# A change to a kernel

A Trainium2 kernel in Tile for eight cores. Each change is traced through the code before it is run; then its result is given, and at the end why.

## The inputs

From the reference program:

~~~python
kernel_name = 'mk_seq_postln_d1_jaxref_r8_22d9c9'
_drawn_inputs = setup_float32
def setup_float32(seed: int=0):
    np.random.seed(seed)
    _w = jnp.asarray
    def _L0_attn_setup():
        import jax, jax.numpy as jnp
        import numpy as np
        B, S, E, H, Dh = (2, 256, 128, 16, 64)
        key = jax.random.key(0)
        ks = jax.random.split(key, 8)
        w = 0.02
        return {'x': jax.random.normal(ks[0], (B, S, E), jnp.float32), 'Wq': jax.random.normal(ks[1], (H, Dh, E), jnp.float32) * w, 'bq': jax.random.normal(ks[2], (H, Dh), jnp.float32) * w, 'Wk': jax.random.normal(ks[3], (H, Dh, E), jnp.float32) * w, 'bk': jax.random.normal(ks[4], (H, Dh), jnp.float32) * w, 'Wv': jax.random.normal(ks[5], (H, Dh, E), jnp.float32) * w, 'bv': jax.random.normal(ks[6], (H, Dh), jnp.float32) * w, 'proj': jax.random.normal(ks[7], (H * Dh, E), jnp.float32) * w}
    _L0_attn_in = _L0_attn_setup()
    def _L0_ffn_setup():
        import jax, jax.numpy as jnp
        import numpy as np
        B, S, H = (2, 128, 128)
        E, I = (16, 64)
        TOP_K = 2
        N_SHARED = 2
        SCALE = 1.0
        IS = I * N_SHARED
        key = jax.random.key(0)
        ks = jax.random.split(key, 8)
        sd = 0.02
        return {'hidden_states': jax.random.normal(ks[0], (B, S, H), jnp.float32), 'gate_w': jax.random.normal(ks[1], (E, H), jnp.float32) * sd, 'w_gate': jax.random.normal(ks[2], (E, H, I), jnp.float32) * sd, 'w_up': jax.random.normal(ks[3], (E, H, I), jnp.float32) * sd, 'w_down': jax.random.normal(ks[4], (E, I, H), jnp.float32) * sd, 'ws_gate': jax.random.normal(ks[5], (H, IS), jnp.float32) * sd, 'ws_up': jax.random.normal(ks[6], (H, IS), jnp.float32) * sd, 'ws_down': jax.random.normal(ks[7], (IS, H), jnp.float32) * sd}
    _L0_ffn_in = _L0_ffn_setup()
    _d = {'L0_attn_x': _L0_attn_in['x'], 'L0_attn_Wq': _L0_attn_in['Wq'], 'L0_attn_bq': _L0_attn_in['bq'], 'L0_attn_Wk': _L0_attn_in['Wk'], 'L0_attn_bk': _L0_attn_in['bk'], 'L0_attn_Wv': _L0_attn_in['Wv'], 'L0_attn_bv': _L0_attn_in['bv'], 'L0_attn_proj': _L0_attn_in['proj'], 'L0_ffn_gate_w': _L0_ffn_in['gate_w'], 'L0_ffn_w_gate': _L0_ffn_in['w_gate'], 'L0_ffn_w_up': _L0_ffn_in['w_up'], 'L0_ffn_w_down': _L0_ffn_in['w_down'], 'L0_ffn_ws_gate': _L0_ffn_in['ws_gate'], 'L0_ffn_ws_up': _L0_ffn_in['ws_up'], 'L0_ffn_ws_down': _L0_ffn_in['ws_down']}
    _x0 = _d['L0_attn_x']
    _d['L0_attn_x'] = jax.random.normal(jax.random.fold_in(jax.random.key(0), 1), (4, 1024, 128), dtype=_x0.dtype)
    del _x0
    return _d
def setup_float32(seed=0):
    import zlib
    import numpy as np
    out = dict(_drawn_inputs(seed))
    spreads = {}
    factors = {'L0_attn_Wq': 8.0,
     'L0_attn_bq': 8.0,
     'L0_attn_Wk': 8.0,
     'L0_attn_bk': 8.0,
     'L0_attn_Wv': 8.0,
     'L0_attn_bv': 8.0,
     'L0_attn_proj': 8.0,
     'L0_ffn_gate_w': 8.0,
     'L0_ffn_w_gate': 8.0,
     'L0_ffn_w_up': 8.0,
     'L0_ffn_w_down': 8.0,
     'L0_ffn_ws_gate': 8.0,
     'L0_ffn_ws_up': 8.0,
     'L0_ffn_ws_down': 8.0}
    for name, (base, spread) in spreads.items():
        noise = np.random.default_rng([zlib.crc32(name.encode()), seed]).standard_normal(out[name].shape)
        drawn = base * np.exp(spread * noise) if base else spread * noise
        out[name] = jnp.asarray(drawn.astype(out[name].dtype))
    for name, factor in factors.items():
        out[name] = (out[name] * factor).astype(out[name].dtype)
    return out
def setup_inputs():
    return {k: jnp.asarray(v).astype(jnp.bfloat16) for k, v in setup_float32(0).items()}
~~~

## The kernel

This version passes the check below.

~~~python
import numpy as np
import concourse.bass as bass
import concourse.tile as tile
from concourse import mybir
F32 = mybir.dt.float32
BF = mybir.dt.bfloat16
ALU = mybir.AluOpType
ACTF = mybir.ActivationFunctionType
def input_shard_spec():
    return {
        "L0_attn_x": (("core_a", "core_b"), None, None),
        "L0_attn_Wq": ("hbm", None, None),
        "L0_attn_Wk": ("hbm", None, None),
        "L0_attn_Wv": ("hbm", None, None),
        "L0_attn_bq": ("hbm", None),
        "L0_attn_bv": ("hbm", None),
    }
def kernel(tc, ins, outs):
    nc = tc.nc
    out = outs[0]
    x = ins["L0_attn_x"]
    sel_np = np.zeros((128, 9, 128), np.float32)
    for c in range(8):
        sel_np[2 * c, c, 0:64] = 1.0
        sel_np[2 * c + 1, c, 64:128] = 1.0
    sel_np[16, 8, :] = 1.0
    sel_dr = nc.inline_tensor(sel_np, name="sel_c")
    with (
        tc.tile_pool(name="const", bufs=1) as cp,
        tc.tile_pool(name="work", bufs=2) as wp,
        tc.tile_pool(name="pp", bufs=6) as pp,
        tc.psum_pool(name="ps_s", bufs=2) as ps_s,
        tc.psum_pool(name="ps_o", bufs=2) as ps_o,
        tc.psum_pool(name="ps_m", bufs=2) as ps_m,
    ):
        x_sb = cp.tile([128, 8, 128], BF, name="x_sb")
        wq = cp.tile([64, 8, 128], BF, name="wq")
        wk = cp.tile([64, 8, 128], BF, name="wk")
        wv = cp.tile([128, 4, 128], BF, name="wv")
        bq = cp.tile([64, 8], BF, name="bq")
        bv = cp.tile([128, 4], BF, name="bv")
        ident_f = cp.tile([128, 128], F32, name="ident_f")
        ident = cp.tile([128, 128], BF, name="ident")
        xres = cp.tile([128, 4, 128], BF, name="xres")
        projd = cp.tile([128, 16, 128], BF, name="projd")
        gw = cp.tile([16, 128], BF, name="gw")
        wg = cp.tile([128, 9, 128], BF, name="wg")
        wu = cp.tile([128, 9, 128], BF, name="wu")
        wd = cp.tile([128, 9, 128], BF, name="wd")
        nc.gpsimd.memset(ident_f[:], 1.0)
        nc.gpsimd.affine_select(
            out=ident[:], in_=ident_f[:], pattern=[[-1, 128]], compare_op=ALU.is_equal,
            fill=0.0, base=0, channel_multiplier=1,
        )
        nc.sync.dma_start(out=x_sb[:], in_=x[0].rearrange("(k p) e -> p k e", p=128))
        nc.scalar.dma_start(out=wq[:], in_=ins["L0_attn_Wq"].rearrange("h d e -> d h e"))
        nc.scalar.dma_start(out=wk[:], in_=ins["L0_attn_Wk"].rearrange("h d e -> d h e"))
        nc.sync.dma_start(
            out=wv[:], in_=ins["L0_attn_Wv"].rearrange("(c two) d e -> (two d) c e", two=2)
        )
        nc.sync.dma_start(out=bq[:], in_=ins["L0_attn_bq"].rearrange("h d -> d h"))
        nc.sync.dma_start(
            out=bv[:], in_=ins["L0_attn_bv"].rearrange("(c two) d -> (two d) c", two=2)
        )
        pid = nc.sync.partition_id()
        hh = pid % 2
        nc.sync.dma_start(
            out=xres[:], in_=x[0][bass.ds(hh * 512, 512), :].rearrange("(k p) e -> p k e", p=128)
        )
        pr = ins["L0_attn_proj"].rearrange("(r d) e -> d r e", d=64)
        nc.sync.dma_start(out=projd[0:64], in_=pr)
        nc.sync.dma_start(out=projd[64:128], in_=pr)
        nc.sync.dma_start(out=gw[:], in_=ins["L0_ffn_gate_w"][:, :])
        for t, a, s in ((wg, "w_gate", "ws_gate"), (wu, "w_up", "ws_up")):
            nc.sync.dma_start(
                out=t[:, 0:8, :].rearrange("h c (e i) -> h (c e) i", e=2),
                in_=ins["L0_ffn_" + a].rearrange("e h i -> h e i"),
            )
            nc.sync.dma_start(out=t[:, 8, :], in_=ins["L0_ffn_" + s][:, :])
        nc.sync.dma_start(
            out=wd[:, 0:8, :],
            in_=ins["L0_ffn_w_down"].rearrange("(c two) i h -> (two i) c h", two=2),
        )
        nc.sync.dma_start(out=wd[:, 8, :], in_=ins["L0_ffn_ws_down"][:, :])
        xT = cp.tile([128, 1024], BF, name="xT")
        xt_ps = ps_m.tile([128, 1024], BF, tag="m", name="xt_ps")
        for k in range(8):
            nc.tensor.transpose(xt_ps[:, k * 128 : (k + 1) * 128], x_sb[:, k, :], ident[:])
        nc.vector.tensor_copy(xT[:, 0:512], xt_ps[:, 0:512])
        nc.scalar.copy(xT[:, 512:1024], xt_ps[:, 512:1024])
        A = cp.tile([128, 8, 128], BF, name="A")
        for half in range(2):
            a_ps = ps_m.tile([128, 4, 128], F32, tag="m", name="a_ps")
            for j in range(4):
                h = half * 4 + j
                nc.tensor.matmul(a_ps[:, j, :], wq[:, h, :], wk[:, h, :], start=True, stop=True)
            if half == 0:
                nc.vector.tensor_copy(A[:, 0:4, :], a_ps[:])
            else:
                nc.scalar.copy(A[:, 4:8, :], a_ps[:])
        gb = cp.tile([128, 8], F32, name="gb")
        gb_ps = ps_m.tile([128, 8], F32, tag="m", name="gb_ps")
        for h in range(8):
            nc.tensor.matmul(gb_ps[:, h : h + 1], wk[:, h, :], bq[:, h : h + 1], start=True, stop=True)
        nc.vector.tensor_copy(gb[:], gb_ps[:])
        wvT = cp.tile([128, 512], BF, name="wvT")
        wv_ps = ps_m.tile([128, 512], BF, tag="m", name="wv_ps")
        for c in range(4):
            nc.tensor.transpose(wv_ps[:, c * 128 : (c + 1) * 128], wv[:, c, :], ident[:])
        nc.vector.tensor_copy(wvT[:], wv_ps[:])
        gwT = cp.tile([128, 16], BF, name="gwT")
        V = cp.tile([128, 8, 8, 66], BF, name="V")
        nc.gpsimd.memset(V[:], 1.0)
        G = cp.tile([128, 8, 1024], BF, name="G")
        zT = cp.tile([128, 4, 16, 64], BF, name="zT")
        rl = cp.tile([128, 4, 8, 2], F32, name="rl")
        eps = cp.tile([128, 1], F32, name="eps")
        nc.gpsimd.memset(eps[:], -0.5)
        sel = cp.tile([128, 9, 128], BF, name="sel")
        nc.gpsimd.dma_start(out=sel[:], in_=sel_dr[:, :, :])
        ces = [cp.tile([128, 128], BF, name=f"ce{i}") for i in range(2)]
        for t in ces:
            nc.gpsimd.memset(t[:], 0.0)
            nc.gpsimd.memset(t[:, 16:17], 0.5)
        def do_G(h):
            for hf in range(2):
                g_ps = ps_m.tile([128, 512], F32, tag="m", name="g_ps")
                nc.tensor.matmul(
                    g_ps[:], A[:, h, :], xT[:, hf * 512 : (hf + 1) * 512], start=True, stop=True
                )
                nc.vector.tensor_scalar_add(
                    G[:, h, hf * 512 : (hf + 1) * 512], g_ps[:], gb[:, h : h + 1]
                )
        def do_V(kt):
            v_ps = ps_m.tile([128, 8, 64], F32, tag="m", name="v_ps")
            nc.tensor.matmul(v_ps[:], xT[:, kt * 128 : (kt + 1) * 128], wvT[:], start=True, stop=True)
            nc.vector.tensor_copy(V[:, kt, :, 0:64], v_ps[:])
        def layernorm_coef(src):
            st6 = wp.tile([128, 6], F32, name="st6")
            mv = wp.tile([128, 2], F32, name="mv")
            ve = wp.tile([128, 1], F32, name="ve")
            rstd = wp.tile([128, 1], F32, name="rstd")
            nc.vector.bn_stats(st6[:], src)
            nc.vector.bn_aggr(mv[:], st6[:])
            nc.vector.tensor_scalar_add(ve[:], mv[:, 1:2], 1e-5)
            nc.gpsimd.tensor_tensor(rstd[:], ve[:], eps[:], op=ALU.pow)
            return mv, rstd
        units = []
        blocks = [(st, kt) for st in range(8) for kt in range(st + 1)]
        for u in range(9):
            units.append(blocks[4 * u : 4 * u + 4])
        recv = [cp.tile([128, 8, 128], BF, name=f"recv{p}") for p in range(4)]
        outsb = [cp.tile([128, 128], BF, name=f"outsb{p}") for p in range(4)]
        def attention(p):
            ptiles = {}
            otile = {}
            def qk_exp(u):
                s_ps = ps_s.tile([128, 2, 512], F32, tag="s", name="s_ps")
                for j, (st, kt) in enumerate(units[u]):
                    for a in range(2):
                        nc.tensor.matmul(
                            s_ps[:, a, j * 128 : (j + 1) * 128],
                            xT[:, kt * 128 : (kt + 1) * 128],
                            G[:, 2 * p + a, st * 128 : (st + 1) * 128],
                            start=True, stop=True,
                        )
                pt = pp.tile([128, 2, 512], BF, tag="p", name="pt")
                nc.scalar.activation(pt[:], s_ps[:], ACTF.Exp, scale=0.125)
                for j, (st, kt) in enumerate(units[u]):
                    if st == kt:
                        sl = pt[:, :, j * 128 : (j + 1) * 128]
                        nc.gpsimd.affine_select(
                            out=sl, in_=sl, pattern=[[0, 2], [1, 128]], compare_op=ALU.is_ge,
                            fill=0.0, base=0, channel_multiplier=-1,
                        )
                ptiles[u] = pt
            def pv(u):
                pt = ptiles.pop(u)
                for j, (st, kt) in enumerate(units[u]):
                    if st % 2 == 0 and kt == 0:
                        otile[st // 2] = ps_o.tile([128, 2, 2, 65], F32, tag="o", name="o_ps")
                    o_ps = otile[st // 2]
                    for a in range(2):
                        nc.tensor.matmul(
                            o_ps[:, st % 2, a, :],
                            pt[:, a, j * 128 : (j + 1) * 128],
                            V[:, kt, 2 * p + a, 0:65],
                            start=(st % 2 == 0 and kt == 0 and a == 0),
                            stop=(st % 2 == 1 and kt == st and a == 1),
                            skip_group_check=True,
                        )
                    if st % 2 == 1 and kt == st:
                        finish(st // 2)
            def finish(q):
                o_ps = otile.pop(q)
                r = rl[:, p, 2 * q : 2 * q + 2, :]
                nc.vector.reciprocal(r, o_ps[:, :, :, 64])
                z = wp.tile([128, 2, 2, 64], BF, name="z")
                nc.vector.tensor_tensor(
                    z[:], o_ps[:, :, :, 0:64],
                    r.unsqueeze(3).to_broadcast([128, 2, 2, 64]), op=ALU.mult,
                )
                zt_ps = ps_m.tile([128, 256], BF, tag="m", name="zt_ps")
                for s in range(2):
                    nc.tensor.transpose(
                        zt_ps[:, s * 128 : (s + 1) * 128],
                        z[:, s, :, :].rearrange("p a d -> p (a d)"), ident[:],
                    )
                nc.vector.tensor_scalar(
                    zT[:, p, :, 16 * q : 16 * q + 16].rearrange("q r i -> q i r"),
                    zt_ps[:].rearrange("q (i r) -> q i r", r=16),
                    bv[:, p : p + 1], 0.125, op0=ALU.add, op1=ALU.mult,
                )
            qk_exp(0)
            for u in range(9):
                if u + 1 < 9:
                    qk_exp(u + 1)
                pv(u)
        def moe(p):
            hp = wp.tile([128, 128], F32, name="hp")
            for a in range(2):
                y_ps = ps_m.tile([128, 128], F32, tag="m", name="y_ps")
                sl = slice(64 * a, 64 * a + 64)
                for r in range(16):
                    nc.tensor.matmul(
                        y_ps[sl, :], zT[sl, p, r, :], projd[sl, r, :],
                        start=(r == 0), stop=(r == 15),
                    )
                nc.vector.tensor_tensor(hp[sl, :], y_ps[sl, :], xres[sl, p, :], op=ALU.add)
            mv, rstd = layernorm_coef(hp[:])
            h = wp.tile([128, 128], F32, name="h")
            hb = wp.tile([128, 128], BF, name="hb")
            nc.vector.tensor_scalar(hb[:], hp[:], mv[:, 0:1], rstd[:], op0=ALU.subtract, op1=ALU.mult)
            nc.vector.tensor_scalar(h[:], hp[:], mv[:, 0:1], rstd[:], op0=ALU.subtract, op1=ALU.mult)
            ht_ps = ps_m.tile([128, 128], BF, tag="m", name="ht_ps")
            nc.tensor.transpose(ht_ps[:], hb[:], ident[:])
            hT = wp.tile([128, 128], BF, name="hT")
            nc.vector.tensor_copy(hT[:], ht_ps[:])
            lg = ps_m.tile([128, 16], F32, tag="m", name="lg")
            nc.tensor.matmul(lg[:], hT[:], gwT[:], start=True, stop=True)
            m8 = wp.tile([128, 8], F32, name="m8")
            nc.vector.max(m8[:], lg[:])
            nm = wp.tile([128, 1], F32, name="nm")
            nc.vector.tensor_scalar_mul(nm[:], m8[:, 0:1], -1.0)
            ex = wp.tile([128, 16], F32, name="ex")
            ssum = wp.tile([128, 1], F32, name="ssum")
            nc.scalar.activation(ex[:], lg[:], ACTF.Exp, bias=nm[:], accum_out=ssum[:])
            msk = wp.tile([128, 16], F32, name="msk")
            nc.vector.scalar_tensor_tensor(
                msk[:], lg[:], m8[:, 1:2], ex[:], op0=ALU.is_ge, op1=ALU.mult
            )
            rs = wp.tile([128, 1], F32, name="rs")
            nc.vector.reciprocal(rs[:], ssum[:])
            ce = ces[p % 2]
            nc.vector.tensor_scalar(ce[:, 0:16], msk[:], rs[:], 0.5, op0=ALU.mult, op1=ALU.mult)
            ct_ps = ps_m.tile([128, 128], BF, tag="m", name="ct_ps")
            nc.tensor.transpose(ct_ps[:], ce[:], ident[:])
            cT = wp.tile([128, 128], BF, name="cT")
            nc.vector.tensor_copy(cT[:], ct_ps[:])
            m3 = wp.tile([128, 9, 128], BF, name="m3")
            for c3 in range(3):
                gp = ps_m.tile([128, 3, 128], F32, tag="m", name="gp")
                for j in range(3):
                    nc.tensor.matmul(gp[:, j, :], wg[:, 3 * c3 + j, :], hT[:], start=True, stop=True)
                up = ps_m.tile([128, 3, 128], F32, tag="m", name="up")
                for j in range(3):
                    nc.tensor.matmul(up[:, j, :], wu[:, 3 * c3 + j, :], hT[:], start=True, stop=True)
                th = wp.tile([128, 3, 128], BF, name="th")
                nc.scalar.activation(th[:], gp[:], ACTF.Tanh, scale=0.5)
                m1 = wp.tile([128, 3, 128], BF, name="m1")
                nc.vector.scalar_tensor_tensor(m1[:], th[:], 1.0, gp[:], op0=ALU.add, op1=ALU.mult)
                m2 = wp.tile([128, 3, 128], BF, name="m2")
                nc.vector.tensor_tensor(m2[:], m1[:], up[:], op=ALU.mult)
                cb = ps_m.tile([128, 3, 128], F32, tag="m", name="cb")
                for j in range(3):
                    c = 3 * c3 + j
                    nc.tensor.matmul(cb[:, j, :], sel[:, c, :], cT[:], start=True, stop=True)
                nc.vector.tensor_tensor(m3[:, 3 * c3 : 3 * c3 + 3, :], m2[:], cb[:], op=ALU.mult)
            f_ps = ps_m.tile([128, 128], F32, tag="m", name="f_ps")
            for c in range(9):
                nc.tensor.matmul(f_ps[:], m3[:, c, :], wd[:, c, :], start=(c == 0), stop=(c == 8))
            o2 = wp.tile([128, 128], F32, name="o2")
            nc.vector.tensor_tensor(o2[:], f_ps[:], h[:], op=ALU.add)
            mv2, rstd2 = layernorm_coef(o2[:])
            nc.vector.tensor_scalar(
                outsb[p][:], o2[:], mv2[:, 0:1], rstd2[:], op0=ALU.subtract, op1=ALU.mult
            )
        do_G(0)
        do_G(1)
        for kt in range(8):
            do_V(kt)
        gw_ps = ps_m.tile([128, 16], BF, tag="m", name="gw_ps")
        nc.tensor.transpose(gw_ps[:], gw[:], ident[0:16, 0:16])
        nc.vector.tensor_copy(gwT[:], gw_ps[:])
        def send(p):
            with tc.collective(
                replica_groups=[list(range(8))], shared_outs=[recv[p][:]], sems=1
            ) as cc:
                (rs_,) = cc.sems
                inc = cc.remote_dma_broadcast_einops(
                    recv[p][:], outsb[p][:], remote_sem=rs_, repeat="R p f -> S p R f"
                )
                cc.wait_inc(rs_, inc, acquire=[recv[p][:]])
            nc.sync.dma_start(
                out=out.rearrange("b s e -> (b s) e").rearrange("(r t q) e -> t q r e", r=8, t=4)[p],
                in_=recv[p][:],
            )
        for p in range(4):
            attention(p)
            if p + 1 < 4:
                do_G(2 * p + 2)
                do_G(2 * p + 3)
            moe(p)
            send(p)
~~~

## The check

Each version is built for the chip and then run in the instruction-level simulator with its race detector on. The run must end, and the outputs must be finite and agree with the reference within bounds. A version can fail by a data race, a semaphore race, a deadlock, NaN or inf, wrong values, a read of memory that it has not written, or a refusal by the build. The simulator fills memory that was never written with NaN and refuses most reads of bytes that still belong to an earlier tile. Tile gives a tile its slot at its first write; tiles of one tag take their slots in the order in which the code first writes them, while other ready work may be reordered; a deadlock over slots is found when the kernel is built.

## Change 1, to the kernel above

~~~diff
--- before.py
+++ after.py
@@ -21,17 +21,18 @@
     x = ins["L0_attn_x"]
     sel_np = np.zeros((128, 9, 128), np.float32)
     for c in range(8):
-        sel_np[2 * c, c, 0:64] = 1.0
-        sel_np[2 * c + 1, c, 64:128] = 1.0
+        sel_np[c, c, 0:64] = 1.0
+        sel_np[8 + c, c, 64:128] = 1.0
     sel_np[16, 8, :] = 1.0
     sel_dr = nc.inline_tensor(sel_np, name="sel_c")
     with (
         tc.tile_pool(name="const", bufs=1) as cp,
         tc.tile_pool(name="work", bufs=2) as wp,
         tc.tile_pool(name="pp", bufs=6) as pp,
-        tc.psum_pool(name="ps_s", bufs=2) as ps_s,
+        tc.psum_pool(name="ps_s", bufs=3) as ps_s,
         tc.psum_pool(name="ps_o", bufs=2) as ps_o,
-        tc.psum_pool(name="ps_m", bufs=2) as ps_m,
+        tc.psum_pool(name="ps_m", bufs=3) as ps_m,
+        tc.manual_schedule(engines={mybir.EngineType.PE, mybir.EngineType.Activation}),
     ):
         x_sb = cp.tile([128, 8, 128], BF, name="x_sb")
         wq = cp.tile([64, 8, 128], BF, name="wq")
@@ -47,18 +48,33 @@
         wg = cp.tile([128, 9, 128], BF, name="wg")
         wu = cp.tile([128, 9, 128], BF, name="wu")
         wd = cp.tile([128, 9, 128], BF, name="wd")
+        sel = cp.tile([128, 9, 128], BF, name="sel")
+        V = cp.tile([128, 8, 8, 66], BF, name="V")
+        gwT = cp.tile([128, 16], BF, name="gwT")
+        G = cp.tile([128, 8, 1024], BF, name="G")
+        zT = cp.tile([128, 4, 16, 64], BF, name="zT")
+        rl = cp.tile([128, 4, 8, 2], F32, name="rl")
+        mhalf = cp.tile([128, 1], F32, name="mhalf")
+        ces = [cp.tile([128, 128], BF, name=f"ce{i}") for i in range(2)]
+        xv = x[0].rearrange("(k p) e -> p k e", p=128)
+        nc.sync.dma_start(out=x_sb[:, 0:4], in_=xv[:, 0:4])
+        nc.scalar.dma_start(out=wq[:], in_=ins["L0_attn_Wq"].rearrange("h d e -> d h e"))
+        nc.scalar.dma_start(out=wk[:], in_=ins["L0_attn_Wk"].rearrange("h d e -> d h e"))
+        nc.sync.dma_start(
+            out=wv[:], in_=ins["L0_attn_Wv"].rearrange("(c two) d e -> (two d) c e", two=2)
+        )
+        nc.sync.dma_start(out=x_sb[:, 4:8], in_=xv[:, 4:8])
+        nc.sync.dma_start(out=bq[:], in_=ins["L0_attn_bq"].rearrange("h d -> d h"))
         nc.gpsimd.memset(ident_f[:], 1.0)
         nc.gpsimd.affine_select(
             out=ident[:], in_=ident_f[:], pattern=[[-1, 128]], compare_op=ALU.is_equal,
             fill=0.0, base=0, channel_multiplier=1,
         )
-        nc.sync.dma_start(out=x_sb[:], in_=x[0].rearrange("(k p) e -> p k e", p=128))
-        nc.scalar.dma_start(out=wq[:], in_=ins["L0_attn_Wq"].rearrange("h d e -> d h e"))
-        nc.scalar.dma_start(out=wk[:], in_=ins["L0_attn_Wk"].rearrange("h d e -> d h e"))
-        nc.sync.dma_start(
-            out=wv[:], in_=ins["L0_attn_Wv"].rearrange("(c two) d e -> (two d) c e", two=2)
-        )
-        nc.sync.dma_start(out=bq[:], in_=ins["L0_attn_bq"].rearrange("h d -> d h"))
+        nc.gpsimd.memset(V[:, :, :, 64:65], 1.0)
+        nc.gpsimd.memset(mhalf[:], -0.5)
+        for t in ces:
+            nc.gpsimd.memset(t[:], 0.0)
+            nc.gpsimd.memset(t[:, 16:17], 0.5)
         nc.sync.dma_start(
             out=bv[:], in_=ins["L0_attn_bv"].rearrange("(c two) d -> (two d) c", two=2)
         )
@@ -70,7 +86,9 @@
         pr = ins["L0_attn_proj"].rearrange("(r d) e -> d r e", d=64)
         nc.sync.dma_start(out=projd[0:64], in_=pr)
         nc.sync.dma_start(out=projd[64:128], in_=pr)
-        nc.sync.dma_start(out=gw[:], in_=ins["L0_ffn_gate_w"][:, :])
+        gwv = ins["L0_ffn_gate_w"].rearrange("(c two) h -> two c h", two=2)
+        for e2 in range(2):
+            nc.sync.dma_start(out=gw[8 * e2 : 8 * e2 + 8, :], in_=gwv[e2])
         for t, a, s in ((wg, "w_gate", "ws_gate"), (wu, "w_up", "ws_up")):
             nc.sync.dma_start(
                 out=t[:, 0:8, :].rearrange("h c (e i) -> h (c e) i", e=2),
@@ -82,59 +100,121 @@
             in_=ins["L0_ffn_w_down"].rearrange("(c two) i h -> (two i) c h", two=2),
         )
         nc.sync.dma_start(out=wd[:, 8, :], in_=ins["L0_ffn_ws_down"][:, :])
+        nc.gpsimd.dma_start(out=sel[:], in_=sel_dr[:, :, :])
         xT = cp.tile([128, 1024], BF, name="xT")
-        xt_ps = ps_m.tile([128, 1024], BF, tag="m", name="xt_ps")
-        for k in range(8):
-            nc.tensor.transpose(xt_ps[:, k * 128 : (k + 1) * 128], x_sb[:, k, :], ident[:])
-        nc.vector.tensor_copy(xT[:, 0:512], xt_ps[:, 0:512])
-        nc.scalar.copy(xT[:, 512:1024], xt_ps[:, 512:1024])
         A = cp.tile([128, 8, 128], BF, name="A")
-        for half in range(2):
+        gb = cp.tile([128, 8], F32, name="gb")
+        wvT = cp.tile([128, 512], BF, name="wvT")
+        def do_xT(half):
+            xt_ps = ps_m.tile([128, 512], BF, tag="m", name="xt_ps")
+            for k in range(4):
+                nc.tensor.transpose(
+                    xt_ps[:, k * 128 : (k + 1) * 128], x_sb[:, 4 * half + k, :], ident[:]
+                )
+            nc.vector.tensor_copy(xT[:, half * 512 : half * 512 + 512], xt_ps[:])
+        def do_A(half):
             a_ps = ps_m.tile([128, 4, 128], F32, tag="m", name="a_ps")
             for j in range(4):
                 h = half * 4 + j
                 nc.tensor.matmul(a_ps[:, j, :], wq[:, h, :], wk[:, h, :], start=True, stop=True)
-            if half == 0:
-                nc.vector.tensor_copy(A[:, 0:4, :], a_ps[:])
-            else:
-                nc.scalar.copy(A[:, 4:8, :], a_ps[:])
-        gb = cp.tile([128, 8], F32, name="gb")
-        gb_ps = ps_m.tile([128, 8], F32, tag="m", name="gb_ps")
-        for h in range(8):
-            nc.tensor.matmul(gb_ps[:, h : h + 1], wk[:, h, :], bq[:, h : h + 1], start=True, stop=True)
-        nc.vector.tensor_copy(gb[:], gb_ps[:])
-        wvT = cp.tile([128, 512], BF, name="wvT")
-        wv_ps = ps_m.tile([128, 512], BF, tag="m", name="wv_ps")
-        for c in range(4):
-            nc.tensor.transpose(wv_ps[:, c * 128 : (c + 1) * 128], wv[:, c, :], ident[:])
-        nc.vector.tensor_copy(wvT[:], wv_ps[:])
-        gwT = cp.tile([128, 16], BF, name="gwT")
-        V = cp.tile([128, 8, 8, 66], BF, name="V")
-        nc.gpsimd.memset(V[:], 1.0)
-        G = cp.tile([128, 8, 1024], BF, name="G")
-        zT = cp.tile([128, 4, 16, 64], BF, name="zT")
-        rl = cp.tile([128, 4, 8, 2], F32, name="rl")
-        eps = cp.tile([128, 1], F32, name="eps")
-        nc.gpsimd.memset(eps[:], -0.5)
-        sel = cp.tile([128, 9, 128], BF, name="sel")
-        nc.gpsimd.dma_start(out=sel[:], in_=sel_dr[:, :, :])
-        ces = [cp.tile([128, 128], BF, name=f"ce{i}") for i in range(2)]
-        for t in ces:
-            nc.gpsimd.memset(t[:], 0.0)
-            nc.gpsimd.memset(t[:, 16:17], 0.5)
-        def do_G(h):
-            for hf in range(2):
-                g_ps = ps_m.tile([128, 512], F32, tag="m", name="g_ps")
+            nc.scalar.copy(A[:, 4 * half : 4 * half + 4, :], a_ps[:])
+        def do_gb():
+            gb_ps = ps_m.tile([128, 8], F32, tag="m", name="gb_ps")
+            for h in range(8):
                 nc.tensor.matmul(
-                    g_ps[:], A[:, h, :], xT[:, hf * 512 : (hf + 1) * 512], start=True, stop=True
-                )
-                nc.vector.tensor_scalar_add(
-                    G[:, h, hf * 512 : (hf + 1) * 512], g_ps[:], gb[:, h : h + 1]
-                )
+                    gb_ps[:, h : h + 1], wk[:, h, :], bq[:, h : h + 1], start=True, stop=True
+                )
+            nc.vector.tensor_copy(gb[:], gb_ps[:])
+        def do_wvT():
+            wv_ps = ps_m.tile([128, 512], BF, tag="m", name="wv_ps")
+            for c in range(4):
+                nc.tensor.transpose(wv_ps[:, c * 128 : (c + 1) * 128], wv[:, c, :], ident[:])
+            nc.vector.tensor_copy(wvT[:], wv_ps[:])
+        def do_gwT():
+            gw_ps = ps_m.tile([128, 16], BF, tag="m", name="gw_ps")
+            nc.tensor.transpose(gw_ps[:], gw[:], ident[0:16, 0:16])
+            nc.vector.tensor_copy(gwT[:], gw_ps[:])
+        def do_G(h, hf):
+            g_ps = ps_m.tile([128, 512], F32, tag="m", name="g_ps")
+            nc.tensor.matmul(
+                g_ps[:], A[:, h, :], xT[:, hf * 512 : (hf + 1) * 512], start=True, stop=True
+            )
+            nc.vector.tensor_scalar_add(
+                G[:, h, hf * 512 : (hf + 1) * 512], g_ps[:], gb[:, h : h + 1]
+            )
         def do_V(kt):
             v_ps = ps_m.tile([128, 8, 64], F32, tag="m", name="v_ps")
             nc.tensor.matmul(v_ps[:], xT[:, kt * 128 : (kt + 1) * 128], wvT[:], start=True, stop=True)
             nc.vector.tensor_copy(V[:, kt, :, 0:64], v_ps[:])
+        blocks = [(st, kt) for st in range(8) for kt in range(st + 1)]
+        units = [
+            (p, a, blocks[4 * g : 4 * g + 4]) for p in range(4) for g in range(9) for a in range(2)
+        ]
+        pts = {}
+        otile = {}
+        pending = []
+        def qk(i):
+            p, a, bl = units[i]
+            s_ps = ps_s.tile([128, 512], F32, tag="s", name="s_ps")
+            for j, (st, kt) in enumerate(bl):
+                nc.tensor.matmul(
+                    s_ps[:, j * 128 : (j + 1) * 128],
+                    xT[:, kt * 128 : (kt + 1) * 128],
+                    G[:, 2 * p + a, st * 128 : (st + 1) * 128],
+                    start=True, stop=True,
+                )
+            pt = pp.tile([128, 512], BF, tag="p", name="pt")
+            nc.scalar.activation(pt[:], s_ps[:], ACTF.Exp, scale=0.125)
+            for j, (st, kt) in enumerate(bl):
+                if st == kt:
+                    sl = pt[:, j * 128 : (j + 1) * 128]
+                    nc.gpsimd.affine_select(
+                        out=sl, in_=sl, pattern=[[1, 128]], compare_op=ALU.is_ge,
+                        fill=0.0, base=0, channel_multiplier=-1,
+                    )
+            pts[i] = pt
+        def pv(i):
+            p, a, bl = units[i]
+            pt = pts.pop(i)
+            for j, (st, kt) in enumerate(bl):
+                q = st // 2
+                if a == 0 and st % 2 == 0 and kt == 0:
+                    otile[p, q] = ps_o.tile([128, 2, 2, 65], F32, tag="o", name="o_ps")
+                o_ps = otile[p, q]
+                nc.tensor.matmul(
+                    o_ps[:, st % 2, a, :],
+                    pt[:, j * 128 : (j + 1) * 128],
+                    V[:, kt, 2 * p + a, 0:65],
+                    start=(st % 2 == 0 and kt == 0 and a == 0),
+                    stop=(st % 2 == 1 and kt == st and a == 1),
+                    skip_group_check=True,
+                )
+                if a == 1 and st % 2 == 1 and kt == st:
+                    finish(p, q)
+        def finish(p, q):
+            o_ps = otile.pop((p, q))
+            r = rl[:, p, 2 * q : 2 * q + 2, :]
+            nc.vector.reciprocal(r, o_ps[:, :, :, 64])
+            z = wp.tile([128, 2, 2, 64], BF, name="z")
+            nc.vector.tensor_tensor(
+                z[:], o_ps[:, :, :, 0:64],
+                r.unsqueeze(3).to_broadcast([128, 2, 2, 64]), op=ALU.mult,
+            )
+            def tr():
+                zt_ps = ps_m.tile([128, 256], BF, tag="m", name="zt_ps")
+                for s in range(2):
+                    nc.tensor.transpose(
+                        zt_ps[:, s * 128 : (s + 1) * 128],
+                        z[:, s, :, :].rearrange("p a d -> p (a d)"), ident[:],
+                    )
+                nc.vector.tensor_scalar(
+                    zT[:, p, :, 16 * q : 16 * q + 16].rearrange("q r i -> q i r"),
+                    zt_ps[:].rearrange("q (i r) -> q i r", r=16),
+                    bv[:, p : p + 1], 0.125, op0=ALU.add, op1=ALU.mult,
+                )
+            pending.append(tr)
+        recv = [cp.tile([128, 8, 128], BF, name=f"recv{p}") for p in range(4)]
+        outsb = [cp.tile([128, 128], BF, name=f"outsb{p}") for p in range(4)]
         def layernorm_coef(src):
             st6 = wp.tile([128, 6], F32, name="st6")
             mv = wp.tile([128, 2], F32, name="mv")
@@ -143,82 +223,15 @@
             nc.vector.bn_stats(st6[:], src)
             nc.vector.bn_aggr(mv[:], st6[:])
             nc.vector.tensor_scalar_add(ve[:], mv[:, 1:2], 1e-5)
-            nc.gpsimd.tensor_tensor(rstd[:], ve[:], eps[:], op=ALU.pow)
+            nc.gpsimd.tensor_tensor(rstd[:], ve[:], mhalf[:], op=ALU.pow)
             return mv, rstd
-        units = []
-        blocks = [(st, kt) for st in range(8) for kt in range(st + 1)]
-        for u in range(9):
-            units.append(blocks[4 * u : 4 * u + 4])
-        recv = [cp.tile([128, 8, 128], BF, name=f"recv{p}") for p in range(4)]
-        outsb = [cp.tile([128, 128], BF, name=f"outsb{p}") for p in range(4)]
-        def attention(p):
-            ptiles = {}
-            otile = {}
-            def qk_exp(u):
-                s_ps = ps_s.tile([128, 2, 512], F32, tag="s", name="s_ps")
-                for j, (st, kt) in enumerate(units[u]):
-                    for a in range(2):
-                        nc.tensor.matmul(
-                            s_ps[:, a, j * 128 : (j + 1) * 128],
-                            xT[:, kt * 128 : (kt + 1) * 128],
-                            G[:, 2 * p + a, st * 128 : (st + 1) * 128],
-                            start=True, stop=True,
-                        )
-                pt = pp.tile([128, 2, 512], BF, tag="p", name="pt")
-                nc.scalar.activation(pt[:], s_ps[:], ACTF.Exp, scale=0.125)
-                for j, (st, kt) in enumerate(units[u]):
-                    if st == kt:
-                        sl = pt[:, :, j * 128 : (j + 1) * 128]
-                        nc.gpsimd.affine_select(
-                            out=sl, in_=sl, pattern=[[0, 2], [1, 128]], compare_op=ALU.is_ge,
-                            fill=0.0, base=0, channel_multiplier=-1,
-                        )
-                ptiles[u] = pt
-            def pv(u):
-                pt = ptiles.pop(u)
-                for j, (st, kt) in enumerate(units[u]):
-                    if st % 2 == 0 and kt == 0:
-                        otile[st // 2] = ps_o.tile([128, 2, 2, 65], F32, tag="o", name="o_ps")
-                    o_ps = otile[st // 2]
-                    for a in range(2):
-                        nc.tensor.matmul(
-                            o_ps[:, st % 2, a, :],
-                            pt[:, a, j * 128 : (j + 1) * 128],
-                            V[:, kt, 2 * p + a, 0:65],
-                            start=(st % 2 == 0 and kt == 0 and a == 0),
-                            stop=(st % 2 == 1 and kt == st and a == 1),
-                            skip_group_check=True,
-                        )
-                    if st % 2 == 1 and kt == st:
-                        finish(st // 2)
-            def finish(q):
-                o_ps = otile.pop(q)
-                r = rl[:, p, 2 * q : 2 * q + 2, :]
-                nc.vector.reciprocal(r, o_ps[:, :, :, 64])
-                z = wp.tile([128, 2, 2, 64], BF, name="z")
-                nc.vector.tensor_tensor(
-                    z[:], o_ps[:, :, :, 0:64],
-                    r.unsqueeze(3).to_broadcast([128, 2, 2, 64]), op=ALU.mult,
-                )
-                zt_ps = ps_m.tile([128, 256], BF, tag="m", name="zt_ps")
-                for s in range(2):
-                    nc.tensor.transpose(
-                        zt_ps[:, s * 128 : (s + 1) * 128],
-                        z[:, s, :, :].rearrange("p a d -> p (a d)"), ident[:],
-                    )
-                nc.vector.tensor_scalar(
-                    zT[:, p, :, 16 * q : 16 * q + 16].rearrange("q r i -> q i r"),
-                    zt_ps[:].rearrange("q (i r) -> q i r", r=16),
-                    bv[:, p : p + 1], 0.125, op0=ALU.add, op1=ALU.mult,
-                )
-            qk_exp(0)
-            for u in range(9):
-                if u + 1 < 9:
-                    qk_exp(u + 1)
-                pv(u)
-        def moe(p):
-            hp = wp.tile([128, 128], F32, name="hp")
-            for a in range(2):
+        class Moe:
+            def __init__(self, p, tail):
+                self.p, self.tail = p, tail
+                self.hp = wp.tile([128, 128], F32, name="hp")
+                self.m3 = wp.tile([128, 9, 128], BF, name="m3")
+            def y(self, a):
+                p = self.p
                 y_ps = ps_m.tile([128, 128], F32, tag="m", name="y_ps")
                 sl = slice(64 * a, 64 * a + 64)
                 for r in range(16):
@@ -226,72 +239,109 @@
                         y_ps[sl, :], zT[sl, p, r, :], projd[sl, r, :],
                         start=(r == 0), stop=(r == 15),
                     )
-                nc.vector.tensor_tensor(hp[sl, :], y_ps[sl, :], xres[sl, p, :], op=ALU.add)
-            mv, rstd = layernorm_coef(hp[:])
-            h = wp.tile([128, 128], F32, name="h")
-            hb = wp.tile([128, 128], BF, name="hb")
-            nc.vector.tensor_scalar(hb[:], hp[:], mv[:, 0:1], rstd[:], op0=ALU.subtract, op1=ALU.mult)
-            nc.vector.tensor_scalar(h[:], hp[:], mv[:, 0:1], rstd[:], op0=ALU.subtract, op1=ALU.mult)
-            ht_ps = ps_m.tile([128, 128], BF, tag="m", name="ht_ps")
-            nc.tensor.transpose(ht_ps[:], hb[:], ident[:])
-            hT = wp.tile([128, 128], BF, name="hT")
-            nc.vector.tensor_copy(hT[:], ht_ps[:])
-            lg = ps_m.tile([128, 16], F32, tag="m", name="lg")
-            nc.tensor.matmul(lg[:], hT[:], gwT[:], start=True, stop=True)
-            m8 = wp.tile([128, 8], F32, name="m8")
-            nc.vector.max(m8[:], lg[:])
-            nm = wp.tile([128, 1], F32, name="nm")
-            nc.vector.tensor_scalar_mul(nm[:], m8[:, 0:1], -1.0)
-            ex = wp.tile([128, 16], F32, name="ex")
-            ssum = wp.tile([128, 1], F32, name="ssum")
-            nc.scalar.activation(ex[:], lg[:], ACTF.Exp, bias=nm[:], accum_out=ssum[:])
-            msk = wp.tile([128, 16], F32, name="msk")
-            nc.vector.scalar_tensor_tensor(
-                msk[:], lg[:], m8[:, 1:2], ex[:], op0=ALU.is_ge, op1=ALU.mult
-            )
-            rs = wp.tile([128, 1], F32, name="rs")
-            nc.vector.reciprocal(rs[:], ssum[:])
-            ce = ces[p % 2]
-            nc.vector.tensor_scalar(ce[:, 0:16], msk[:], rs[:], 0.5, op0=ALU.mult, op1=ALU.mult)
-            ct_ps = ps_m.tile([128, 128], BF, tag="m", name="ct_ps")
-            nc.tensor.transpose(ct_ps[:], ce[:], ident[:])
-            cT = wp.tile([128, 128], BF, name="cT")
-            nc.vector.tensor_copy(cT[:], ct_ps[:])
-            m3 = wp.tile([128, 9, 128], BF, name="m3")
-            for c3 in range(3):
-                gp = ps_m.tile([128, 3, 128], F32, tag="m", name="gp")
-                for j in range(3):
-                    nc.tensor.matmul(gp[:, j, :], wg[:, 3 * c3 + j, :], hT[:], start=True, stop=True)
-                up = ps_m.tile([128, 3, 128], F32, tag="m", name="up")
-                for j in range(3):
-                    nc.tensor.matmul(up[:, j, :], wu[:, 3 * c3 + j, :], hT[:], start=True, stop=True)
-                th = wp.tile([128, 3, 128], BF, name="th")
-                nc.scalar.activation(th[:], gp[:], ACTF.Tanh, scale=0.5)
-                m1 = wp.tile([128, 3, 128], BF, name="m1")
-                nc.vector.scalar_tensor_tensor(m1[:], th[:], 1.0, gp[:], op0=ALU.add, op1=ALU.mult)
-                m2 = wp.tile([128, 3, 128], BF, name="m2")
+                nc.vector.tensor_tensor(self.hp[sl, :], y_ps[sl, :], xres[sl, p, :], op=ALU.add)
+                if a == 1:
+                    mv, rstd = layernorm_coef(self.hp[:])
+                    self.hb = wp.tile([128, 128], BF, name="hb")
+                    nc.vector.tensor_scalar(
+                        self.hb[:], self.hp[:], mv[:, 0:1], rstd[:], op0=ALU.subtract, op1=ALU.mult
+                    )
+                    self.h = wp.tile([128, 128], F32, name="h")
+                    nc.gpsimd.tensor_scalar(
+                        self.h[:], self.hp[:], mv[:, 0:1], rstd[:], op0=ALU.subtract, op1=ALU.mult
+                    )
+            def ht(self):
+                ht_ps = ps_m.tile([128, 128], BF, tag="m", name="ht_ps")
+                nc.tensor.transpose(ht_ps[:], self.hb[:], ident[:])
+                self.hT = wp.tile([128, 128], BF, name="hT")
+                nc.vector.tensor_copy(self.hT[:], ht_ps[:])
+            def lg(self):
+                lg = ps_m.tile([128, 16], F32, tag="m", name="lg")
+                nc.tensor.matmul(lg[:], self.hT[:], gwT[:], start=True, stop=True)
+                m8 = wp.tile([128, 8], F32, name="m8")
+                nc.vector.max(m8[:], lg[:])
+                nm = wp.tile([128, 1], F32, name="nm")
+                nc.vector.tensor_scalar_mul(nm[:], m8[:, 0:1], -1.0)
+                ex = wp.tile([128, 16], F32, name="ex")
+                ssum = wp.tile([128, 1], F32, name="ssum")
+                nc.scalar.activation(ex[:], lg[:], ACTF.Exp, bias=nm[:], accum_out=ssum[:])
+                msk = wp.tile([128, 16], F32, name="msk")
+                nc.vector.scalar_tensor_tensor(
+                    msk[:], lg[:], m8[:, 1:2], ex[:], op0=ALU.is_ge, op1=ALU.mult
+                )
+                rs = wp.tile([128, 1], F32, name="rs")
+                nc.vector.reciprocal(rs[:], ssum[:])
+                self.ce = ces[self.p % 2]
+                nc.vector.tensor_scalar(
+                    self.ce[:, 0:16], msk[:], rs[:], 0.5, op0=ALU.mult, op1=ALU.mult
+                )
+            def ct(self):
+                ct_ps = ps_m.tile([128, 128], BF, tag="m", name="ct_ps")
+                nc.tensor.transpose(ct_ps[:], self.ce[:], ident[:])
+                self.cT = wp.tile([128, 128], BF, name="cT")
+                nc.vector.tensor_copy(self.cT[:], ct_ps[:])
+                if not self.tail:
+                    self.cb = wp.tile([128, 8, 128], BF, name="cb_sb")
+                    for e2 in range(2):
+                        nc.sync.dma_start(
+                            out=self.cb[64 * e2 : 64 * e2 + 64],
+                            in_=self.cT[8 * e2 : 8 * e2 + 8, :].unsqueeze(0).to_broadcast([64, 8, 128]),
+                        )
+            def g(self, c4):
+                self.gp = ps_m.tile([128, 4, 128], F32, tag="m", name="gp")
+                for j in range(4):
+                    nc.tensor.matmul(self.gp[:, j, :], wg[:, 4 * c4 + j, :], self.hT[:], start=True, stop=True)
+                self.th = wp.tile([128, 4, 128], F32, name="th")
+                nc.scalar.activation(self.th[:], self.gp[:], ACTF.Tanh, scale=0.5)
+            def u(self, c4):
+                up = ps_m.tile([128, 4, 128], F32, tag="m", name="up")
+                for j in range(4):
+                    nc.tensor.matmul(up[:, j, :], wu[:, 4 * c4 + j, :], self.hT[:], start=True, stop=True)
+                m1 = wp.tile([128, 4, 128], BF, name="m1")
+                nc.vector.scalar_tensor_tensor(
+                    m1[:], self.th[:], 1.0, self.gp[:], op0=ALU.add, op1=ALU.mult
+                )
+                m2 = wp.tile([128, 4, 128], BF, name="m2")
                 nc.vector.tensor_tensor(m2[:], m1[:], up[:], op=ALU.mult)
-                cb = ps_m.tile([128, 3, 128], F32, tag="m", name="cb")
-                for j in range(3):
-                    c = 3 * c3 + j
-                    nc.tensor.matmul(cb[:, j, :], sel[:, c, :], cT[:], start=True, stop=True)
-                nc.vector.tensor_tensor(m3[:, 3 * c3 : 3 * c3 + 3, :], m2[:], cb[:], op=ALU.mult)
-            f_ps = ps_m.tile([128, 128], F32, tag="m", name="f_ps")
-            for c in range(9):
-                nc.tensor.matmul(f_ps[:], m3[:, c, :], wd[:, c, :], start=(c == 0), stop=(c == 8))
-            o2 = wp.tile([128, 128], F32, name="o2")
-            nc.vector.tensor_tensor(o2[:], f_ps[:], h[:], op=ALU.add)
-            mv2, rstd2 = layernorm_coef(o2[:])
-            nc.vector.tensor_scalar(
-                outsb[p][:], o2[:], mv2[:, 0:1], rstd2[:], op0=ALU.subtract, op1=ALU.mult
-            )
-        do_G(0)
-        do_G(1)
-        for kt in range(8):
-            do_V(kt)
-        gw_ps = ps_m.tile([128, 16], BF, tag="m", name="gw_ps")
-        nc.tensor.transpose(gw_ps[:], gw[:], ident[0:16, 0:16])
-        nc.vector.tensor_copy(gwT[:], gw_ps[:])
+                if not self.tail:
+                    self.m2s = getattr(self, "m2s", []) + [m2]
+                    nc.gpsimd.tensor_tensor(
+                        self.m3[:, 4 * c4 : 4 * c4 + 4, :], m2[:], self.cb[:, 4 * c4 : 4 * c4 + 4, :],
+                        op=ALU.mult,
+                    )
+                else:
+                    cb = ps_m.tile([128, 4, 128], F32, tag="m", name="cb")
+                    for j in range(4):
+                        nc.tensor.matmul(
+                            cb[:, j, :], sel[:, 4 * c4 + j, :], self.cT[:], start=True, stop=True
+                        )
+                    nc.vector.tensor_tensor(
+                        self.m3[:, 4 * c4 : 4 * c4 + 4, :], m2[:], cb[:], op=ALU.mult
+                    )
+            def gu8(self):
+                gp = ps_m.tile([128, 2, 128], F32, tag="m", name="gu8")
+                nc.tensor.matmul(gp[:, 0, :], wg[:, 8, :], self.hT[:], start=True, stop=True)
+                nc.tensor.matmul(gp[:, 1, :], wu[:, 8, :], self.hT[:], start=True, stop=True)
+                th = wp.tile([128, 128], F32, name="th8")
+                nc.scalar.activation(th[:], gp[:, 0, :], ACTF.Tanh, scale=0.5)
+                m1 = wp.tile([128, 128], BF, name="m18")
+                nc.vector.scalar_tensor_tensor(m1[:], th[:], 1.0, gp[:, 0, :], op0=ALU.add, op1=ALU.mult)
+                nc.vector.scalar_tensor_tensor(
+                    self.m3[:, 8, :], m1[:], 0.5, gp[:, 1, :], op0=ALU.mult, op1=ALU.mult
+                )
+            def f(self):
+                p = self.p
+                f_ps = ps_m.tile([128, 128], F32, tag="m", name="f_ps")
+                order = [8] + list(range(8))
+                for n, c in enumerate(order):
+                    nc.tensor.matmul(f_ps[:], self.m3[:, c, :], wd[:, c, :], start=(n == 0), stop=(n == 8))
+                o2 = wp.tile([128, 128], F32, name="o2")
+                nc.vector.tensor_tensor(o2[:], f_ps[:], self.h[:], op=ALU.add)
+                mv2, rstd2 = layernorm_coef(o2[:])
+                nc.vector.tensor_scalar(
+                    outsb[p][:], o2[:], mv2[:, 0:1], rstd2[:], op0=ALU.subtract, op1=ALU.mult
+                )
+                send(p)
         def send(p):
             with tc.collective(
                 replica_groups=[list(range(8))], shared_outs=[recv[p][:]], sems=1
@@ -305,10 +355,61 @@
                 out=out.rearrange("b s e -> (b s) e").rearrange("(r t q) e -> t q r e", r=8, t=4)[p],
                 in_=recv[p][:],
             )
-        for p in range(4):
-            attention(p)
-            if p + 1 < 4:
-                do_G(2 * p + 2)
-                do_G(2 * p + 3)
-            moe(p)
-            send(p)
+        do_xT(0)
+        do_A(0)
+        do_gb()
+        do_G(0, 0)
+        do_G(1, 0)
+        do_wvT()
+        do_xT(1)
+        slots = {}
+        def at(p, k, fn, *args):
+            slots.setdefault(18 * p + k, []).append((fn, args))
+        for kt, k in ((2, 0), (3, 2), (4, 4), (5, 6), (6, 9), (7, 11)):
+            at(0, k, do_V, kt)
+        at(0, 1, do_G, 0, 1)
+        at(0, 2, do_G, 1, 1)
+        at(0, 5, do_A, 1)
+        at(0, 8, do_G, 2, 0)
+        at(0, 10, do_G, 2, 1)
+        at(0, 12, do_G, 3, 0)
+        at(0, 13, do_G, 3, 1)
+        at(0, 15, do_gwT)
+        moes = {}
+        def mo(p, name, *args):
+            if p not in moes:
+                moes[p] = Moe(p, True)
+            getattr(moes[p], name)(*args)
+        STAGES = [
+            (1, "y", 0), (2, "y", 1), (5, "ht"), (6, "lg"), (7, "g", 0), (9, "ct"), (10, "u", 0),
+            (11, "g", 1), (12, "u", 1), (13, "gu8"), (17, "f"),
+        ]
+        for p in range(1, 4):
+            for k, name, *args in STAGES:
+                at(p, k, mo, p - 1, name, *args)
+            if p < 3:
+                at(p, 3, do_G, 2 * p + 2, 0)
+                at(p, 4, do_G, 2 * p + 2, 1)
+                at(p, 14, do_G, 2 * p + 3, 0)
+                at(p, 15, do_G, 2 * p + 3, 1)
+        N = len(units)
+        qk(0)
+        do_V(0)
+        qk(1)
+        do_V(1)
+        for i in range(N):
+            if i + 2 < N:
+                qk(i + 2)
+            pend, pending[:] = pending[:], []
+            for fn in pend:
+                fn()
+            for fn, args in slots.get(i, []):
+                fn(*args)
+            pv(i)
+        for fn in pending:
+            fn()
+        for name, *args in [
+            ("y", 0), ("y", 1), ("ht",), ("lg",), ("g", 0), ("gu8",), ("ct",), ("u", 0), ("g", 1),
+            ("u", 1), ("f",),
+        ]:
+            mo(3, name, *args)
~~~

### Trace

1. Hunks in order.
   - `sel_np` moves its ones to rows c and 8+c.
   - `ps_s` and `ps_m` go to bufs=3, and `tc.manual_schedule` covers PE and Activation.
   - Const tiles and memsets move up; `x_sb` loads in two halves; only column 64 of `V` is memset; `eps` becomes `mhalf`.
   - `gw` loads as two 8-row halves.
   - Setup becomes functions (`do_xT`, `do_A`, `do_gb`, `do_wvT`, `do_gwT`, `do_G(h, hf)`).
   - Attention is split per head into 72 units (tags s, p, o), with zT transposes deferred through `pending`.
   - `moe` becomes class `Moe`, with chunks in groups of 4 and chunk 8 separate.
   - The driver interleaves the later setup functions and the `Moe` stages of the first three p with the units through `slots`.

2. PSUM space. `s_ps` is 512 F32, 2048 bytes, one bank. The pools take 3 + 2 + 3 = 8 banks, exactly the number there is. `gp`, `up` and `cb` of [128,4,128] F32 are 2048 bytes, and `gu8` is 1024 bytes. No matmul output leaves its bank.

3. Expert order. Does the new row order match in all places? `gwv` is "two c h", so `gw[8*e2 + c]` holds expert 2c+e2, and logit columns follow. `sel_np[c, c, 0:64]` picks expert 2c and `sel_np[8 + c, c, 64:128]` picks 2c+1. `wd` is loaded as "(two i) c h", so partitions 0 to 63 of chunk c are expert 2c; `wg` and `wu` keep expert 2c in columns 0:64. These agree, and top-2 by `m8[:, 1:2]` ignores order.

4. Unit indices. Blocks start for st = 0..7 at 0, 1, 3, 6, 10, 15, 21, 28. Unit index is 18p + 2g + a, and `qk(i + 2)` precedes the slots of i.
   - G, p=0: st 4 first appears at block 10, g=2, units 4 and 5. `qk(4)` is emitted at i=2, after `at(0, 1, do_G, 0, 1)`. `qk(5)` is emitted at i=3, after `at(0, 2, do_G, 1, 1)`. Both halves exist in time, the second by one trip.
   - G, p=1: heads 2 and 3 are done at trips 8 to 13, and `qk(18)` is at i=16. They use A rows 0:4.
   - G, p=2: heads 4 and 5 are written at 21, 22, 32, 33; `qk(36)` is at 34. A half 1 was made at trip 5. The p=3 trips are the same, 18 later.

5. V before its read. Block (2,2) is 5, unit 2, against `do_V(2)` at 0. kt=3: block 9, unit 4, written at 2. kt=4: block 14, unit 6, written at 4. kt=5: block 20, unit 10, at 6. kt=6: block 27, unit 12, at 9. kt=7: block 35, unit 16, at 11. `V[:, :, :, 64:65]` is memset, and the read `0:65` stops short of column 65, which nobody writes. No NaN enters from there.

6. The o tiles, two slots. q spans blocks 0-2, 3-9, 10-20, 21-35. Unit 0 (g=0, a=0) opens q=0 and, at block 3, q=1. Unit 1 finishes q=0. Unit 4 opens q=2 while q=1 lives until unit 5. Unit 10 opens q=3 while q=2 finishes in unit 11. At unit 18 q=3 of p=0 has finished in unit 17. Never more than two are live.

7. Accumulation flags in the o bank. Could a later group's start wipe a partial sum? Only `st % 2 == 0 and kt == 0 and a == 0` starts. In unit 0 this is the bank's first matmul; head 1 comes in unit 1 with start False. The Trainium skill's PSUM page says such first matmuls find the bits clear and overwrite, given disjoint columns, which `[st % 2, a, :]` gives. The finish reads come after the a=1, odd st, kt==st matmul, the group's last.

8. Mask. Each `sl` is now [128,128] with `[[1, 128]]` and multiplier -1: kept where query index ≥ key partition. Same condition as with the dropped [0,2] dimension.

9. zT. q=3 of p finishes at trip 18p+17; its `tr` runs in trip 18p+18, and `y` at 18(p+1)+1. For p=3 the leftover `pending` runs before the final list. `tr` closes over the p, q, z of its own `finish` call, so no late binding mixes groups.

10. Slot deadlock in tag m with PE held in code order. `gp` survives from `g` (k=7) to `u` (k=10) while `ct_ps` and `up` take slots. Suppose `up` needs gp's slot: gp's last reader is m1, `self.th[:], 1.0, self.gp[:]`, which needs only th and gp, not `up`. DVE is not in the manual set, so m1 can go ahead of `up`. Then m2 frees `up`, and `cb` follows. In the tail, g(0), gu8, ct, up: gu8 is freed by its own m3 write, which waits for nothing later on PE.

11. Cycle between PE and ACT? `qk(i+2)` needs a third s slot, freed by exp(i-1), which precedes everything of trip i in ACT's order. Tanh and the lg exp follow matmuls issued earlier. `pt` has 6 slots and three live. Every wait points to earlier code, so no ring forms.

12. Moe data. `mo` always builds `Moe(p, True)`, so the DMA broadcast branch with `cb_sb` never runs. `ct` (9) precedes `u` (10); `gwT` is made at trip 15 and first read at 24. m3: `u(0)` writes 0:4, `u(1)` 4:8, `gu8` writes 8; `f` reads all nine, start at n=0. Chunk 8 formerly got 0.5 from `ce[:, 16]`; now 0.5 is the scalar in `gu8`. The other chunks still get it through `ce`.

13. Lifetimes in `wp`, two slots: `h` lives k=2 to 17 and the next is 18 trips later; `hT`, `cT`, `m3` likewise. The attributes `hT`/`ht` and `cT`/`ct` differ in case and do not clobber methods.

14. Operands. `nc.gpsimd.tensor_scalar` reads hp, mv, rstd, all SBUF. Each DVE op has at most one PSUM tensor: gp with th, up with m1, cb with m2, `gp[:, 1, :]` with m18. Partition starts are 0 or 64 for y; 8 appears only in a DMA to `gw`.

15. Collective. `send(p)` now sits in `f`, after `outsb[p]` is written, with its own recv[p] and the same `wait_inc`; all cores run the same order p=0..3. The definition of `manual_schedule` is not printed and is not guessed at.

16. Weighing. No fault found. The riskiest new access is G for head 1, half 1, at `qk(5)`, closed by `at(0, 2, do_G, 1, 1)`; next is the long-lived gp, closed by m1 not needing `up`. The forecast is a pass, with remaining doubt on the manual order.

Verdict before the run: it passes the check (chance of passing: 84 in 100).

### Result

The version passed the check.

## Why change 1 passed

A near version read memory that it had not written, or went out of bounds:

~~~text
concourse.bass_interp.WorkerFailure: Worker process crashed during simulation: 1 (exit code 1), 2 (exit code 1), 3 (exit code 1), 4 (exit code 1), 5 (exit code 1), 6 (exit code 1), 7 (exit code 1), 8 (exit code 1)
Worker 1 raised RuntimeError: Attempt to read data for sbuf tensor G_131 (id: 23) accessed memory that's uninitialized
(The other workers' errors are in this exception's `raised`, and on stderr.)
~~~

From that version to this one:

~~~diff
--- before.py
+++ after.py
@@ -369,5 +369,5 @@
             at(0, k, do_V, kt)
         at(0, 1, do_G, 0, 1)
-        at(0, 3, do_G, 1, 1)
+        at(0, 2, do_G, 1, 1)
         at(0, 5, do_A, 1)
         at(0, 8, do_G, 2, 0)
~~~

The easiest place to break was the first read of head 1's second G half. Unit 5 is p=0, g=2, a=1 and holds blocks 8 to 11; blocks 10 and 11 have st=4, so `G[:, 2 * p + a, st * 128 : (st + 1) * 128]` reads columns 512 to 639 of head 1. The loop emits `qk(i + 2)` before the slots of trip i, so `qk(5)` is emitted at i=3, ahead of trip 3's own slots. The line `at(0, 2, do_G, 1, 1)` writes columns 512 to 1023 at trip 2, one trip earlier.

The near version had `at(0, 3, do_G, 1, 1)`. There the write stands after `qk(5)` in the code, so the read depends on no earlier write. The run stopped with "sbuf tensor G_131 (id: 23) accessed memory that's uninitialized". The message names G but no instruction; the code shows that it is unit 5's read, since those columns are the only ones that the moved line leaves unwritten at their first read.

The deciding rule comes from the code and the message: a read must follow its write in emission order, since a write placed later supplies nothing to it.

On a chip. No chip run of this version is shown, and a pass in the simulator leaves that open.

The trace in hindsight. Step 4 decided it: it ran unit 5 by hand and named `at(0, 2, do_G, 1, 1)`, the exact line that the near version lacks. Step 16 named the same access as the riskiest.

Step 14 has one false phrase: "8 appears only in a DMA to `gw`". The line `in_=self.cT[8 * e2 : 8 * e2 + 8, :]` also starts at partition 8; it too is a DMA, in a branch that `Moe(p, True)` never takes.

The pass settles, for the simulator, the doubt about the manual order and the slot reuse of step 10. Step 15 says that the unprinted definition of `manual_schedule` is not guessed at, but steps 10 and 11 assume one: PE and ACT held in code order, DVE free.

To carry over. When a software-pipelined loop emits a look-ahead read before its slot table, compute for each producer in the table the first unit that reads its half, and check that its slot is in an earlier trip than the one that emits that read.
